# Order of the level-0 products and PSUM evacuation for the first token block, `l0(0, 0)`, in a four-layer Strassen–Winograd kernel

A Trainium2 kernel in Tile, reviewed for correctness before it was run.

## The reference

~~~python
import numpy as np
import jax
import jax.numpy as jnp
def _softmax(x, axis=-1):
    return jax.nn.softmax(x, axis=axis)
def _gelu(x):
    return jax.nn.gelu(x, approximate=True)
def _silu(x):
    return jax.nn.silu(x)
def _sigmoid(x):
    return jax.nn.sigmoid(x)
def _layernorm(x, axis=-1, eps=1e-05):
    m = jnp.mean(x, axis=axis, keepdims=True)
    v = jnp.var(x, axis=axis, keepdims=True)
    return (x - m) / jnp.sqrt(v + eps)
def _scatter_add(tgt, idx, src, axis=0):
    return tgt.at[idx].add(src)
def _segment_sum(src, seg, n):
    return jax.ops.segment_sum(src, seg, n)
kernel_name = 'mk_cond_resid_d4_seqx_r4_c98ce7'
def setup_inputs(seed: int=0):
    np.random.seed(seed)
    _w = jnp.asarray
    def _rec_inputs():
        import jax
        import jax.numpy as jnp
        _rk = jax.random.key(seed)
        x = -7.109e-05 + 0.9999 * jax.random.normal(jax.random.fold_in(_rk, 1), (32, 64, 1024), jnp.float32)
        _lenS = 64 - jax.random.randint(jax.random.fold_in(_rk, 7), (32,), 0, max(1, 64 // 4) + 1, jnp.int32)
        _lenS2 = 64 - jax.random.randint(jax.random.fold_in(_rk, 8), (32,), 0, max(1, 64 // 4) + 1, jnp.int32)
        itok_B_0_15 = jax.random.randint(jax.random.fold_in(_rk, 11), (32,), 0, 16, jnp.int32)
        itok_B_0_2 = jax.random.randint(jax.random.fold_in(_rk, 12), (32,), 0, 3, jnp.int32)
        itok_B_0_7 = jax.random.randint(jax.random.fold_in(_rk, 13), (32,), 0, 8, jnp.int32)
        return (x, itok_B_0_15, itok_B_0_2, itok_B_0_7)
    x, itok_B_0_15, itok_B_0_2, itok_B_0_7 = _rec_inputs()
    def _L0_cond_setup():
        import jax, jax.numpy as jnp
        import numpy as np
        B, C, T = (64, 64, 1024)
        S, D = (16, 64)
        key = jax.random.key(seed)
        k1, k2, k3 = jax.random.split(key, 3)
        x = jax.random.normal(k1, (B, C, T), dtype=jnp.float32)
        condition = jax.random.randint(k2, (B,), 0, S, dtype=jnp.int64)
        bound = float(np.sqrt(6.0 / C))
        weights = jax.random.uniform(k3, (S, C, D), dtype=jnp.float32, minval=-bound, maxval=bound)
        return {'x': x, 'condition': condition, 'weights': weights}
    _L0_cond_all = _L0_cond_setup()
    _L0_cond_in = {k: v for k, v in _L0_cond_all.items() if k in ('weights',)}
    del _L0_cond_all
    def _L1_cond_setup():
        import jax, jax.numpy as jnp
        import numpy as np
        SCALING = 16.0 / 16
        key = jax.random.key(seed)
        k1, k2, k3, k4, k5 = jax.random.split(key, 5)
        B, S, D_IN, D_OUT, R, N_ADPT = (8, 512, 1024, 1024, 16, 16)
        x = jax.random.normal(k1, (B, S, D_IN), dtype=jnp.float32)
        adapter_indices = jax.random.randint(k2, (B,), 0, N_ADPT, dtype=jnp.int32)
        W = jax.random.normal(k3, (D_IN, D_OUT), dtype=jnp.float32) * 0.02
        lora_A = jax.random.normal(k4, (N_ADPT, D_IN, R), dtype=jnp.float32) * 0.02
        lora_B = jax.random.normal(k5, (N_ADPT, R, D_OUT), dtype=jnp.float32) * 0.02
        return {'x': x, 'adapter_indices': adapter_indices, 'W': W, 'lora_A': lora_A, 'lora_B': lora_B}
    _L1_cond_all = _L1_cond_setup()
    _L1_cond_in = {k: v for k, v in _L1_cond_all.items() if k in ('W', 'lora_A', 'lora_B')}
    del _L1_cond_all
    def _L2_cond_setup():
        import jax, jax.numpy as jnp
        import numpy as np
        B, S, D_IN, D_OUT = (4, 512, 1024, 1024)
        R, NUM_LABELERS = (32, 5)
        LORA_SCALING = 16 / 32
        key = jax.random.key(seed)
        k1, k2, k3, k4, k5 = jax.random.split(key, 5)
        x = jax.random.normal(k1, (B, S, D_IN), dtype=jnp.float32)
        labeler_index = jax.random.randint(k2, (B,), 0, NUM_LABELERS, dtype=jnp.int64)
        W = jax.random.normal(k3, (D_OUT, D_IN), dtype=jnp.float32) * 0.02
        lora_A = jax.random.normal(k4, (NUM_LABELERS, D_IN, R), dtype=jnp.float32) * 0.02
        lora_B_w = jax.random.normal(k5, (D_OUT, R), dtype=jnp.float32) * 0.02
        return {'x': x, 'labeler_index': labeler_index, 'W': W, 'lora_A': lora_A, 'lora_B_w': lora_B_w}
    _L2_cond_all = _L2_cond_setup()
    _L2_cond_in = {k: v for k, v in _L2_cond_all.items() if k in ('W', 'lora_A', 'lora_B_w')}
    del _L2_cond_all
    def _L3_cond_setup():
        import jax, jax.numpy as jnp
        import numpy as np
        TOP_K = 2
        LANG_BIAS = 5.0
        SCALING = 32.0 / 16.0
        LANGUAGE_PAD_ID = -1
        key = jax.random.key(seed)
        ks = jax.random.split(key, 6)
        B, T, D, O, E, R = (4, 512, 1024, 1024, 8, 16)
        x = jax.random.normal(ks[0], (B, T, D), dtype=jnp.float32)
        language_ids = jax.random.randint(ks[1], (B,), 0, E).astype(jnp.int64)
        W = jax.random.normal(ks[2], (O, D), dtype=jnp.float32) * (1.0 / np.sqrt(D))
        Wr = jax.random.normal(ks[3], (E, D), dtype=jnp.float32) * (1.0 / np.sqrt(D))
        A = jax.random.normal(ks[4], (E, R, D), dtype=jnp.float32) * (1.0 / np.sqrt(D))
        Bm = jax.random.normal(ks[5], (O, R), dtype=jnp.float32) * 0.0
        Bm = jnp.broadcast_to(Bm, (E, O, R)) + jax.random.normal(ks[5], (E, O, R), dtype=jnp.float32) * 0.02
        return {'x': x, 'language_ids': language_ids, 'W': W, 'Wr': Wr, 'A': A, 'B': Bm}
    _L3_cond_all = _L3_cond_setup()
    _L3_cond_in = {k: v for k, v in _L3_cond_all.items() if k in ('W', 'Wr', 'A', 'B')}
    del _L3_cond_all
    return {'x': x, 'itok_B_0_15': itok_B_0_15, 'itok_B_0_2': itok_B_0_2, 'itok_B_0_7': itok_B_0_7, 'L0_cond_weights': _L0_cond_in['weights'], 'L1_cond_W': _L1_cond_in['W'], 'L1_cond_lora_A': _L1_cond_in['lora_A'], 'L1_cond_lora_B': _L1_cond_in['lora_B'], 'L2_cond_W': _L2_cond_in['W'], 'L2_cond_lora_A': _L2_cond_in['lora_A'], 'L2_cond_lora_B_w': _L2_cond_in['lora_B_w'], 'L3_cond_W': _L3_cond_in['W'], 'L3_cond_Wr': _L3_cond_in['Wr'], 'L3_cond_A': _L3_cond_in['A'], 'L3_cond_B': _L3_cond_in['B']}
def reference(x, itok_B_0_15, itok_B_0_2, itok_B_0_7, L0_cond_weights, L1_cond_W, L1_cond_lora_A, L1_cond_lora_B, L2_cond_W, L2_cond_lora_A, L2_cond_lora_B_w, L3_cond_W, L3_cond_Wr, L3_cond_A, L3_cond_B):
    import jax
    import jax.numpy as jnp
    def _L0_cond_ref(x, condition, weights):
        import jax, jax.numpy as jnp
        import numpy as np
        B, C, T = (64, 64, 1024)
        S, D = (16, 64)
        W = weights[condition]
        return jnp.einsum('bct,bcd->bdt', x, W)
    def _L1_cond_ref(x, adapter_indices, W, lora_A, lora_B):
        import jax, jax.numpy as jnp
        import numpy as np
        SCALING = 16.0 / 16
        base_out = jnp.einsum('bsi,io->bso', x, W)
        A = lora_A[adapter_indices]
        Bm = lora_B[adapter_indices]
        xr = jnp.einsum('bsi,bir->bsr', x, A)
        lora_out = jnp.einsum('bsr,bro->bso', xr, Bm)
        return base_out + lora_out * SCALING
    def _L2_cond_ref(x, labeler_index, W, lora_A, lora_B_w):
        import jax, jax.numpy as jnp
        import numpy as np
        B, S, D_IN, D_OUT = (4, 512, 1024, 1024)
        R, NUM_LABELERS = (32, 5)
        LORA_SCALING = 16 / 32
        base = jnp.einsum('bsi,oi->bso', x, W)
        labelers_A = lora_A[labeler_index]
        low = jnp.einsum('bsi,bir->bsr', x, labelers_A)
        delta = jnp.einsum('bsr,or->bso', low, lora_B_w) * LORA_SCALING
        return base + delta
    def _L3_cond_ref(x, language_ids, W, Wr, A, B):
        import jax, jax.numpy as jnp
        import numpy as np
        TOP_K = 2
        LANG_BIAS = 5.0
        SCALING = 32.0 / 16.0
        LANGUAGE_PAD_ID = -1
        base = jnp.einsum('btd,od->bto', x, W)
        E = Wr.shape[0]
        logits = jnp.einsum('btd,ed->bte', x.astype(jnp.float32), Wr.astype(jnp.float32))
        expert_targets = language_ids
        valid = expert_targets >= 0
        tgt = jnp.where(valid, expert_targets, 0)
        bias = jax.nn.one_hot(tgt, E, dtype=logits.dtype) * LANG_BIAS
        bias = jnp.where(valid[:, None], bias, 0.0)
        logits = logits + bias[:, None, :]
        topw, topi = jax.lax.top_k(logits, TOP_K)
        weights = jax.nn.softmax(topw, axis=-1)
        gates = jnp.sum(jax.nn.one_hot(topi, E, dtype=weights.dtype) * weights[..., None], axis=-2)
        gates = gates.astype(x.dtype)
        h = jnp.einsum('btd,erd->bter', x, A)
        lora_out = jnp.einsum('bter,bte,eor->bto', h, gates, B)
        return base + SCALING * lora_out
    x = x + _L0_cond_ref(x, itok_B_0_15, L0_cond_weights)
    x = x + _L1_cond_ref(x, itok_B_0_15, L1_cond_W, L1_cond_lora_A, L1_cond_lora_B)
    x = x + _L2_cond_ref(x, itok_B_0_2, L2_cond_W, L2_cond_lora_A, L2_cond_lora_B_w)
    x = x + _L3_cond_ref(x, itok_B_0_7, L3_cond_W, L3_cond_Wr, L3_cond_A, L3_cond_B)
    return x
_drawn_inputs = setup_inputs
def setup_inputs(seed=0):
    import zlib
    import numpy as np
    out = dict(_drawn_inputs(seed))
    spreads = {}
    factors = {'L2_cond_lora_A': 2.927, 'L2_cond_lora_B_w': 2.919}
    for name, (base, spread) in spreads.items():
        noise = np.random.default_rng([zlib.crc32(name.encode()), seed]).standard_normal(out[name].shape)
        drawn = base * np.exp(spread * noise) if base else spread * noise
        out[name] = jnp.asarray(drawn.astype(out[name].dtype))
    for name, factor in factors.items():
        out[name] = (out[name] * factor).astype(out[name].dtype)
    return out
~~~

## The kernel before

This version deadlocked:

~~~text
DeadlockException: Deadlock detected!
Tile w0_2_2676 (needed by I-2677, InstMemset from kernel.py::136) is waiting for a slot of tag 'w0' of pool 'gath' (bufs=2); all of that tag's slots are held by w0_0_104, w0_1_301.
Tile A11_1_844 (needed by I-845, InstDMACopy from kernel.py::85) is waiting for a slot of tag 'A11' of pool 'raw' (bufs=1); all of that tag's slots are held by A11_0_158.
Tile A12_1_1287 (needed by I-1288, InstDMACopy from kernel.py::85) is waiting for a slot of tag 'A12' of pool 'raw' (bufs=1); all of that tag's slots are held by A12_0_178.
Tile xx_0_0_3_195 (needed by I-196, InstActivation from kernel.py::70) is waiting for a slot of tag 'tp' of pool 'part' (bufs=3); all of that tag's slots are held by xx_0_0_0_148, xx_0_0_1_153, xx_0_0_2_175.
Tile x_0_1_3_345 (needed by I-346, InstDMACopy from kernel.py::148) is waiting for a slot of tag 'st' of pool 'stage' (bufs=4); all of that tag's slots are held by x_0_0_3_156, x_0_1_0_339, x_0_1_1_341, x_0_1_2_343.
If the tiles on a line above must be live at the same time, raise bufs= for their tag or give some of them another tag.
  line 618, in kernel: with tile.TileContext(nc, schedule_with_timeline_sim=True) as tc:
~~~

~~~python
from contextlib import ExitStack, nullcontext
import concourse.bass as bass
import concourse.tile as tile
from concourse import mybir
from concourse._compat import with_exitstack
from concourse.masks import make_identity
F32 = mybir.dt.float32
F16 = mybir.dt.float16
I32 = mybir.dt.int32
U32 = mybir.dt.uint32
AF = mybir.ActivationFunctionType
ALU = mybir.AluOpType
PSUM = bass.MemoryType.PSUM
P = 128
D = 1024
KC = D // P
NB = 4
HB = 512
HALVES = 2
E, R3 = 8, 16
R1, R2 = 16, 32
HC = E * R3 + E
SX = 16.0
SW = 256.0
POOL_LOW = True
STEPS = ("P1", "P2", "P6", "P7", "P4", "P5", "P3")
@with_exitstack
def kernel_body(ctx: ExitStack, tc, x, idx, cst, w0, wts, a1, b1, a2, b2, a3, b3, out):
    nc = tc.nc
    pool = lambda name, bufs, **kw: ctx.enter_context(tc.tile_pool(name=name, bufs=bufs, **kw))
    const = pool("const", 1)
    raw = pool("raw", 1)
    state = pool("state", 7)
    wring = pool("wring", 2)
    tring = pool("tring", 6)
    stage = pool("stage", 4)
    part = pool("part", 3)
    gat = pool("gath", 1)
    small = pool("small", 2)
    psum = pool("psum", 8, space=PSUM)
    def bank(shape, dtype, name):
        return psum.tile(shape, dtype, tag="b", name=name)
    def block(name):
        return state.tile([P, 4, HB], F32, tag="x", name=name)
    ident = const.tile([P, P], F16, name="ident")
    make_identity(nc, ident)
    idx_sb = const.tile([P, 128], I32, name="idx_sb")
    nc.sync.dma_start(idx_sb, idx)
    cst_sb = const.tile([P, 208], F32, name="cst_sb")
    nc.sync.dma_start(cst_sb, cst)
    eye64 = cst_sb[:, 0:64]
    own1 = const.tile([P, P], F16, name="own1")
    nc.vector.tensor_copy(own1, cst_sb[:, 64:192])
    own1 = own1.rearrange("p (j n) -> p j n", j=1).to_broadcast([P, NB, P])
    own2 = cst_sb[:, 192:194]
    iota8 = cst_sb[:, 200:208]
    offs = const.tile([P, 96], I32, name="offs")
    for lo, hi, rows, col in ((0, 16, 64, 112), (48, 64, 16, 113)):
        nc.vector.tensor_scalar(offs[:, lo:hi], idx_sb[:, lo:hi], rows, None, ALU.mult)
        nc.vector.tensor_tensor(
            offs[:, lo:hi], offs[:, lo:hi], idx_sb[:, col : col + 1].to_broadcast([P, hi - lo]), ALU.add)
    bias = const.tile([P, 16, E], F32, name="bias")
    last_split = [None]
    def hold(dma, until):
        if until is not None:
            how = mybir.DependencyInfo(mybir.DependencyClass.Sync, mybir.DependencyReason.DATA)
            tc.add_manual_dep(dma.ins, until.ins.name, how, reason="loads in the order of need")
        return dma
    def split(src, hi, lo, scale):
        first = nc.scalar.activation(hi, src, AF.Copy, scale=scale)
        nc.vector.scalar_tensor_tensor(lo, src, scale, hi, ALU.mult, ALU.subtract)
        last_split[0] = first
        return first
    def gather(dst, src, col):
        return nc.gpsimd.indirect_dma_start(
            out=dst, out_offset=None, in_=src,
            in_offset=bass.IndirectOffsetOnAxis(ap=offs[:, col : col + 1], axis=0),
        )
    raws = {}
    PIECES = [slice(0, 2 * HB), slice(2 * HB, 4 * HB)]
    def load_raw(ph, name, after=None):
        lam = ph % 3
        i, j = int(name[1]) - 1, int(name[2]) - 1
        t = raw.tile([P, 4 * HB], F32, tag=name, name=f"{name}_{ph}")
        hold(nc.sync.dma_start(t, wts[lam, i * 2 + j]), after)
        if lam == 2 and i == j:
            for k in range(4):
                d = t[:, k * (HB + P) : k * (HB + P) + P]
                nc.gpsimd.tensor_tensor(d, d, ident, ALU.add)
        raws[name] = t
    def sums(ph):
        A11, A12, A21, A22 = (raws[n] for n in ("A11", "A12", "A21", "A22"))
        res = []
        for n, p in enumerate(PIECES):
            nc.gpsimd.tensor_tensor(A11[:, p], A11[:, p], A21[:, p], ALU.subtract)
            s = part.tile([P, 2 * HB], F32, tag="tp", name=f"s2_{ph}_{n}")
            nc.gpsimd.tensor_tensor(s, A22[:, p], A11[:, p], ALU.subtract)
            nc.gpsimd.tensor_tensor(A12[:, p], A12[:, p], s, ALU.subtract)
            res.append(s)
        return res
    def prep_w(g):
        if g >= 6 * len(STEPS):
            return
        ph, st = g // len(STEPS), STEPS[g % len(STEPS)]
        blk = wring.tile([P, 2, 4 * HB], F16, tag="w", name=f"w_{ph}_{st}")
        if st == "P6":
            src = sums(ph)
        else:
            t = raws[{"P1": "A11", "P2": "A12", "P7": "A11", "P4": "A22", "P5": "A21", "P3": "A12"}[st]]
            src = [t[:, p] for p in PIECES]
        for n, p in enumerate(PIECES):
            if st == "P5":
                nc.gpsimd.tensor_tensor(src[n], src[n], raws["A22"][:, p], ALU.add)
            split(src[n], blk[:, 0, p], blk[:, 1, p], -SW if st == "P4" else SW)
        wblk[g] = blk
        if ph < 5:
            for name in {"P7": ("A11",), "P5": ("A22", "A21"), "P3": ("A12",)}.get(st, ()):
                load_raw(ph + 1, name)
    wblk = {}
    X = [[None, None], [None, None]]
    def hl_tile(name):
        return tring.tile([P, 2, 4, HB], F16, tag="t", name=name)
    def split_block(src, name, pool_low=False):
        t = hl_tile(name)
        for p in range(2):
            k = slice(2 * p, 2 * p + 2)
            if pool_low:
                nc.scalar.copy(t[:, 0, k, :], src[:, k, :])
                nc.gpsimd.tensor_tensor(t[:, 1, k, :], src[:, k, :], t[:, 0, k, :], ALU.subtract)
            else:
                split(src[:, k, :], t[:, 0, k, :], t[:, 1, k, :], 1.0)
        return t
    def load_w0(H, q, after=None):
        s = H * 2 + q
        b = gat.tile([P, 2, NB, P], F16, tag="w0", name=f"w0_{s}", bufs=2)
        nc.gpsimd.memset(b, 0.0)
        for j in range(NB):
            g = gat.tile([P, 64], F32, tag="g0", name=f"g0_{s}_{j}", bufs=NB)
            hold(gather(g, w0, s * NB + j), after)
            nc.vector.scalar_tensor_tensor(g, g, SW, eye64, ALU.mult, ALU.add)
            for h in range(2):
                r = slice(h * 64, h * 64 + 64)
                nc.vector.tensor_copy(b[r, 0, j, r], g[r])
                nc.vector.tensor_tensor(b[r, 1, j, r], g[r], b[r, 0, j, r], ALU.subtract)
        return b
    def load_x(H, q, j, after=None):
        t = stage.tile([P, D], F32, tag="st", name=f"x_{H}_{q}_{j}")
        hold(nc.sync.dma_start(t, x[H * 8 + q * 4 + j]), after)
        return t
    def l0_loads(H, q, n=NB, after=None):
        return load_w0(H, q, after), {j: load_x(H, q, j) for j in range(n)}
    def l0(H, q, loaded, halves):
        w, xs = loaded
        for i in range(2):
            X[i][q] = block(f"x{i}{q}_{H}")
        goal, xx, ps = [X[0][q], X[1][q]], {}, {}
        def split_x(j):
            xx[j] = part.tile([P, 2, D], F16, tag="tp", name=f"xx_{H}_{q}_{j}")
            return split(xs[j], xx[j][:, 0], xx[j][:, 1], SX)
        def product(j, i):
            p = ps[j, i] = bank([P, 4, P], F32, f"l0_{H}_{q}_{j}_{i}")
            for k in range(4):
                kk = slice((i * 4 + k) * P, (i * 4 + k + 1) * P)
                nc.tensor.matmul(p[:, k, :], xx[j][:, 0, kk], w[:, 0, j, :], start=True, stop=False)
                nc.tensor.matmul(p[:, k, :], xx[j][:, 0, kk], w[:, 1, j, :], start=False, stop=False)
                nc.tensor.matmul(p[:, k, :], xx[j][:, 1, kk], w[:, 0, j, :], start=False, stop=True)
        def take_halves(j, i):
            no = slice(j * P, (j + 1) * P)
            split(ps[j, i], halves[i][:, 0, :, no], halves[i][:, 1, :, no], 1.0 / SW)
        def take(j, i):
            nc.scalar.activation(goal[i][:, :, j * P : (j + 1) * P], ps[j, i], AF.Copy, scale=1.0 / SW)
        def step(j):
            split_x(j)
            for i in range(2):
                product(j, i)
                if halves is not None:
                    take_halves(j, i)
                take(j, i)
        if (H, q) != (0, 0):
            return [lambda j=j: step(j) for j in range(NB)]
        for j in range(NB + 1):
            if j < NB:
                at = split_x(j)
            if j < 2:
                xs[j + 2] = load_x(H, q, j + 2, after=at)
            if j == 1:
                load_raw(0, "A11", after=at)
            if j == 2:
                load_raw(0, "A12", after=at)
            if j > 0:
                product(j - 1, 0)
                take_halves(j - 1, 0)
            if j == 3:
                prep_w(0)
        for j in range(NB):
            product(j, 1)
            take_halves(j, 1)
        for j in range(NB):
            take(j, 0)
            take(j, 1)
    chosen = []
    def load_a(H, q, src, rank, col, lab, after=None):
        n = KC * rank
        t = tring.tile([P, 2 * NB * KC, 2 * R2], F16, tag="t", name=f"{lab}_{H}_{q}")
        per = D // n
        for b0 in range(0, 2 * NB, per):
            g = stage.tile([P, D], F32, tag="st", name=f"{lab}f_{H}_{q}_{b0}")
            for b in range(per):
                c = col + (H * 2 + q) * 2 * NB + b0 + b
                with tc.issue_after(chosen[-8].ins) if len(chosen) >= 8 else nullcontext():
                    v = nc.sync.value_load(idx_sb[0:1, c : c + 1], min_val=0, max_val=src.shape[0] - 1)
                    chosen.append(nc.sync.dma_start(
                        g[:, b * n : (b + 1) * n], src[bass.ds(v, 1)].rearrange("b p c -> p (b c)")))
                hold(chosen[-1], after)
            gv = g.rearrange("p (c r) -> p c r", r=rank)
            c = slice(b0 * KC, (b0 + per) * KC)
            split(gv, t[:, c, 0:rank], t[:, c, rank : 2 * rank], SW)
        return t.rearrange("p (b k) r -> p b k r", k=KC)
    def load_b1(H, q, after=None):
        all_ = tring.tile([P, NB, D], F16, tag="t", name=f"b1_{H}_{q}")
        for j in range(NB):
            g = stage.tile([P, D], F32, tag="st", name=f"b1f_{H}_{q}_{j}")
            hold(gather(g, b1, 48 + (H * 2 + q) * NB + j), after)
            t = all_[:, j, :]
            nc.scalar.activation(t, g, AF.Copy, scale=SW)
            nc.vector.scalar_tensor_tensor(t[64:128], g[64:128], SW, t[64:128], ALU.mult, ALU.subtract)
        return all_
    def stack(lab, m):
        st = small.tile([P, NB, P], F16, tag="stk", name=f"stk{lab}", bufs=1)
        v = st.rearrange("p j (a h r) -> p j a h r", a=2, h=2)
        mb = m.rearrange("p j (a r) -> p j a r", a=1).to_broadcast([P, NB, 2, 32])
        nc.vector.tensor_copy(v[:, :, :, 0, :], mb)
        nc.vector.tensor_tensor(v[:, :, :, 1, :], mb, v[:, :, :, 0, :], ALU.subtract)
        return st
    def turn(lab, st, own=None):
        pt = bank([P, NB, P], F16, f"tr{lab}")
        for j in range(NB):
            nc.tensor.transpose(pt[:, j, :], st[:, j, :], ident)
        t = small.tile([P, NB, P], F16, tag="stT", name=f"stT{lab}")
        if own is None:
            nc.vector.tensor_copy(t, pt)
        else:
            nc.vector.tensor_tensor(t, pt, own, ALU.mult)
        return t
    def operand(k, ts):
        return ts[k // 4], k % 4
    def down1_low(H, q, ts, a):
        lab = f"a{H}{q}"
        ps = bank([P, NB, 64], F32, f"dn{lab}")
        for j in range(NB):
            n = slice(j * P, (j + 1) * P)
            o = ps[:, j, :].rearrange("p (b r) -> p b r", b=2)
            for k in range(KC):
                t, kc = operand(k, ts)
                ab = a[:, 2 * j : 2 * j + 2, k, 0 : 2 * R1]
                last = k == KC - 1
                both = lambda **f: nc.tensor.matmul(o, t[:, 0, kc, n], ab, **f)
                one = lambda **f: nc.tensor.matmul(o[:, :, 0:R1], t[:, 1, kc, n], ab[:, :, 0:R1], **f)
                if k == 0:
                    both(start=True, stop=False)
                    one(start=False, stop=False)
                else:
                    one(start=False, stop=False)
                    both(start=False, stop=last)
        pv = ps.rearrange("p j (b h r) -> p (j b) h r", b=2, h=2)
        u = small.tile([P, NB, 32], F32, tag="u", name=f"u{lab}", bufs=1)
        uv = u.rearrange("p j (b r) -> p (j b) r", b=2)
        nc.scalar.activation(uv, pv[:, :, 1, :], AF.Copy, scale=1.0 / SW)
        m = small.tile([P, NB, 32], F32, tag="m", name=f"m{lab}", bufs=1)
        mv = m.rearrange("p j (b r) -> p (j b) r", b=2)
        nc.vector.scalar_tensor_tensor(mv, pv[:, :, 0, :], 1.0 / SW, uv, ALU.mult, ALU.add)
        return stack(lab, m)
    def down2_low(H, q, ts, a):
        lab = f"b{H}{q}"
        ps = bank([P, NB, 64], F32, f"dn{lab}")
        for j in range(NB):
            n = slice(j * P, (j + 1) * P)
            o = ps[:, j, :].rearrange("p (b r) -> p b r", b=2)
            for k in range(KC):
                t, kc = operand(k, ts)
                ah = a[:, 2 * j : 2 * j + 2, k, 0:R2]
                al = a[:, 2 * j : 2 * j + 2, k, R2 : 2 * R2]
                nc.tensor.matmul(o, t[:, 0, kc, n], ah, start=(k == 0), stop=False)
                nc.tensor.matmul(o, t[:, 0, kc, n], al, start=False, stop=False)
                nc.tensor.matmul(o, t[:, 1, kc, n], ah, start=False, stop=(k == KC - 1))
        u = small.tile([P, NB, 32], F32, tag="u", name=f"u{lab}", bufs=1)
        nc.vector.tensor_scalar(u, ps[:, :, 32:64], own2[:, 1:2], None, ALU.mult)
        m = small.tile([P, NB, 32], F32, tag="m", name=f"m{lab}", bufs=1)
        nc.vector.scalar_tensor_tensor(m, ps[:, :, 0:32], own2[:, 0:1], u, ALU.mult, ALU.add)
        return stack(lab, m)
    def router(H, q, j, ts):
        blk = (H * 2 + q) * NB + j
        n = slice(j * P, (j + 1) * P)
        ps = bank([P, HC], F32, f"r_{blk}")
        for k in range(KC):
            t, kc = operand(k, ts)
            nc.tensor.matmul(ps, t[:, 0, kc, n], a3s[:, 0, k, :], start=(k == 0), stop=False)
            nc.tensor.matmul(ps, t[:, 0, kc, n], a3s[:, 1, k, :], start=False, stop=False)
            nc.tensor.matmul(ps, t[:, 1, kc, n], a3s[:, 0, k, :], start=False, stop=(k == KC - 1))
        lg = small.tile([P, E], F32, tag="lg", name=f"lg_{blk}")
        nc.vector.scalar_tensor_tensor(lg, ps[:, P:HC], 1.0 / (SX * SW), bias[:, blk, :], ALU.mult, ALU.add)
        mx = small.tile([P, 8], F32, tag="mx", name=f"mx_{blk}")
        nc.vector.max(out=mx, in_=lg)
        mi = small.tile([P, 8], U32, tag="mi", name=f"mi_{blk}")
        nc.vector.max_index(out=mi, in_max=mx, in_values=lg)
        mf = small.tile([P, 2], F32, tag="mf", name=f"mf_{blk}")
        nc.vector.tensor_copy(mf, mi[:, 0:2])
        ex = small.tile([P, 2], F32, tag="ex", name=f"ex_{blk}")
        nc.vector.tensor_scalar(ex, mx[:, 0:2], mx[:, 0:1], None, ALU.subtract)
        nc.scalar.activation(ex, ex, AF.Exp)
        sm = small.tile([P, 1], F32, tag="sm1", name=f"sm_{blk}")
        nc.vector.tensor_tensor(sm, ex[:, 0:1], ex[:, 1:2], ALU.add)
        nc.vector.reciprocal(sm, sm)
        wt = small.tile([P, 2], F32, tag="wt", name=f"wt_{blk}")
        nc.vector.tensor_scalar(wt, ex, sm, 2.0 / SW, ALU.mult, ALU.mult)
        g1 = small.tile([P, E], F32, tag="g1", name=f"g1_{blk}")
        nc.vector.tensor_scalar(g1, iota8, mf[:, 0:1], wt[:, 0:1], ALU.is_equal, ALU.mult)
        g2 = small.tile([P, E], F32, tag="g2", name=f"g2_{blk}")
        nc.vector.tensor_scalar(g2, iota8, mf[:, 1:2], wt[:, 1:2], ALU.is_equal, ALU.mult)
        nc.vector.tensor_tensor(g1, g1, g2, ALU.add)
        hg = small.tile([P, E, R3], F32, tag="hg", name=f"hg_{blk}")
        nc.vector.tensor_tensor(
            hg, ps[:, 0:P].rearrange("p (e r) -> p e r", e=E),
            g1.rearrange("p (e r) -> p e r", r=1).to_broadcast([P, E, R3]), ALU.mult)
        st = small.tile([P, 2, P], F16, tag="st3", name=f"st3_{blk}", bufs=4)
        hgf = hg.rearrange("p e r -> p (e r)")
        nc.vector.tensor_copy(st[:, 0, :], hgf)
        nc.vector.tensor_tensor(st[:, 1, :], hgf, st[:, 0, :], ALU.subtract)
        return st
    def router_turn(H, q, sts):
        res = []
        for j, st in enumerate(sts):
            blk = (H * 2 + q) * NB + j
            pt = bank([P, 2, P], F16, f"tr3_{blk}")
            for h in range(2):
                nc.tensor.transpose(pt[:, h, :], st[:, h, :], ident)
            t = small.tile([P, 2, P], F16, tag="gT", name=f"gT_{blk}", bufs=4)
            nc.vector.tensor_copy(t, pt)
            res.append(t)
        return res
    def phase(ph, b_ops, avec0, bvec0, at):
        H, lam = ph // 3, ph % 3
        s = 1.0 / SW if lam < 2 else 1.0 / (SX * SW)
        g0 = ph * len(STEPS)
        B11, B21 = b_ops
        ops = {"P1": B11, "P2": B21}
        low, ups, avec, bvec = {}, {}, {0: avec0, 1: None}, {0: bvec0}
        def lora_down(q, ts):
            if lam == 2:
                low[q] = []
                return [lambda j=j: low[q].append(router(H, q, j, ts)) for j in range(NB)]
            return [lambda: low.update({q: (down1_low, down2_low)[lam](H, q, ts, avec[q])})]
        def lora_turn(q):
            ups[q] = router_turn(H, q, low[q]) if lam == 2 else turn(f"{lam}{H}{q}", low[q], own1 if lam == 0 else None)
        def lora_up(ps, i, q, u, last=False):
            f = dict(start=False, stop=last, skip_group_check=True)
            c = slice(i * HB + u * P, i * HB + (u + 1) * P)
            if lam == 0:
                for j in range(NB):
                    nc.tensor.matmul(ps[:, j * P : (j + 1) * P], bvec[q][:, j, c], ups[q][:, j, :], **f)
            elif lam == 1:
                nc.tensor.matmul(ps, b2st[:, c], ups[q].rearrange("p j n -> p (j n)"), **f)
            else:
                c = slice(i * HB, (i + 1) * HB)
                t = ups[q][u]
                f["stop"] = False
                nc.tensor.matmul(ps, t[:, 0, :], b3s[:, 0, c], **f)
                nc.tensor.matmul(ps, t[:, 0, :], b3s[:, 1, c], **f)
                f["stop"] = last
                nc.tensor.matmul(ps, t[:, 1, :], b3s[:, 0, c], **f)
        def unit(ps, step, u, start, lora=None):
            w = wblk[g0 + STEPS.index(step)].rearrange("p h (k o) -> p h k o", k=4)
            t = ops[step]
            c = slice(u * P, (u + 1) * P)
            todo = [(a, b, k) for k in range(4) for a, b in ((0, 0), (0, 1), (1, 0))]
            def product(n):
                a, b, k = todo[n]
                f = dict(start=start and n == 0, stop=n == len(todo) - 1, skip_group_check=not start)
                if lam < 2:
                    nc.tensor.matmul(ps, w[:, a, k, c], t[:, b, k, :], **f)
                else:
                    nc.tensor.matmul(ps, t[:, a, k, c], w[:, b, k, :], **f)
            def close():
                lora_up(ps, *lora, u)
                product(len(todo) - 1)
            for n in range(len(todo) - (lora is not None)):
                product(n)
            return close
        def mm(step, u):
            return bank([P, HB], F32, f"{step}_{ph}_{u}")
        def done(t, i, q, u):
            if lam == 2:
                blk = (H * 2 + q) * NB + u
                nc.sync.dma_start(out[blk, :, i * HB : (i + 1) * HB], t[:, u, :])
        stt = nc.vector.scalar_tensor_tensor
        x11, x12, x21, x22 = X[0][0], X[0][1], X[1][0], X[1][1]
        def add(t, u, ps, base=None):
            base = t if base is None else base
            stt(t[:, u, :], ps, s, base[:, u, :], ALU.mult, ALU.add)
        def copy(t, u, ps):
            nc.scalar.activation(t[:, u, :], ps, AF.Copy, scale=s)
        def copied(name, ps, u, kept={}):
            if u % 2 == 0:
                kept[name] = part.tile([P, 2, HB], F32, tag="tp", name=f"{name}_{ph}_{u}")
            copy(kept[name], u % 2, ps)
            return kept[name][:, u % 2, :]
        prep_w(g0 + 1)
        pa = [mm("P1", u) for u in range(4)]
        c11 = block(f"c11_{ph}")
        todo = at("P1") + lora_down(0, (B11, B21))
        for u in range(4):
            unit(pa[u], "P1", u, True)
            if lam < 2:
                add(c11, u, pa[u], x11)
            else:
                copy(c11, u, pa[u])
            if len(todo) > 3 - u:
                todo.pop(0)()
        while todo:
            todo.pop(0)()
        x12, x22 = X[0][1], X[1][1]
        T1 = block(f"t1_{ph}")
        T4 = block(f"t4_{ph}")
        ops["P6"] = hl_tile(f"T2_{ph}")
        for p in range(2):
            k = slice(2 * p, 2 * p + 2)
            nc.vector.tensor_tensor(T1[:, k, :], x12[:, k, :], x11[:, k, :], ALU.subtract)
            T2 = part.tile([P, 2, HB], F32, tag="tp", name=f"T2f_{ph}_{p}")
            nc.vector.tensor_tensor(T2, x22[:, k, :], T1[:, k, :], ALU.subtract)
            split(T2, ops["P6"][:, 0, k, :], ops["P6"][:, 1, k, :], 1.0)
            nc.gpsimd.tensor_tensor(T4[:, k, :], T2, x21[:, k, :], ALU.subtract)
        prep_w(g0 + 2)
        at("P2")
        pb, close = [None] * 4, [None] * 4
        def closed(u):
            close[u]()
            add(c11, u, pb[u])
            done(c11, 0, 0, u)
        for u in range(4):
            pb[u] = mm("P2", u)
            close[u] = unit(pb[u], "P2", u, True, lora=(0, 0))
            if u == 1:
                lora_turn(0)
            if u > 1:
                closed(u - 2)
        closed(2)
        closed(3)
        ops["P7"] = hl_tile(f"T3_{ph}")
        for p in range(2):
            k = slice(2 * p, 2 * p + 2)
            T3 = part.tile([P, 2, HB], F32, tag="tp", name=f"T3f_{ph}_{p}")
            nc.gpsimd.tensor_tensor(T3, x22[:, k, :], x12[:, k, :], ALU.subtract)
            split(T3, ops["P7"][:, 0, k, :], ops["P7"][:, 1, k, :], 1.0)
        prep_w(g0 + 3)
        B12 = split_block(x12, f"B12_{ph}", POOL_LOW)
        ops["P3"] = B22 = split_block(x22, f"B22_{ph}")
        if avec[1] is None and lam < 2:
            avec[1] = fetch_a(ph, 1)
        c12, c21, c22 = (x12, x21, x22) if lam < 2 else (block(f"c{n}_{ph}") for n in ("12", "21", "22"))
        for u in range(4):
            unit(pa[u], "P6", u, False)
            if lam < 2:
                nc.gpsimd.tensor_tensor(c12[:, u, :], c12[:, u, :], copied("u2", pa[u], u), ALU.add)
            else:
                copy(c12, u, pa[u])
        prep_w(g0 + 4)
        todo = lora_down(1, (B12, B22))
        for u in range(4):
            unit(pa[u], "P7", u, False)
            if lam < 2:
                nc.gpsimd.tensor_tensor(c21[:, u, :], c21[:, u, :], copied("u3", pa[u], u), ALU.add)
            else:
                copy(c21, u, pa[u])
            if todo:
                todo.pop(0)()
        ops["P4"] = split_block(T4, f"T4_{ph}")
        X[0][0], X[1][0], X[0][1], X[1][1] = c11, c21, c12, c22
        prep_w(g0 + 5)
        todo = at("P4")
        ops["P5"] = split_block(T1, f"T1_{ph}")
        if lam == 0:
            bvec[1] = load_b1(H, 1)
        for u in range(4):
            pd = mm("P4", u)
            close = unit(pd, "P4", u, True, lora=(1, 0))
            if u == 0:
                lora_turn(1)
            close()
            add(c21, u, pd)
            done(c21, 1, 0, u)
            lora_up(pa[u], 1, 1, u, last=True)
            if lam < 2:
                add(c22, u, pa[u])
            else:
                copy(c22, u, pa[u])
            if todo:
                todo.pop(0)()
        prep_w(g0 + 6)
        todo = at("P5")
        pe = [mm("P5", u) for u in range(4)]
        for u in range(4):
            unit(pe[u], "P5", u, True)
            add(c22, u, pe[u])
            done(c22, 1, 1, u)
            if todo:
                todo.pop(0)()
        prep_w(g0 + 7)
        for u in range(4):
            unit(pe[u], "P3", u, False, lora=(0, 1))()
            add(c12, u, pe[u])
            done(c12, 0, 1, u)
    def fetch_a(ph, q, after=None):
        if ph % 3 == 0:
            return load_a(ph // 3, q, a1, R1, 16, "a1", after)
        if ph % 3 == 1:
            return load_a(ph // 3, q, a2, R2, 64, "a2", after)
    def first_ops(H):
        return hl_tile(f"B11_{H * 3}"), hl_tile(f"B21_{H * 3}")
    nxt = {"ops": first_ops(0)}
    l0(0, 0, l0_loads(0, 0, 2), nxt["ops"])
    at = last_split[0]
    second = l0_loads(0, 1)
    nxt["a"] = fetch_a(0, 0, at)
    load_raw(0, "A21", at)
    load_raw(0, "A22", at)
    nxt["b"] = load_b1(0, 0, at)
    b2st = const.tile([P, D], F16, name="b2st")
    b3s = const.tile([P, 2, D], F16, name="b3s")
    a3s = const.tile([P, 2, KC, HC], F16, name="a3s")
    def load_lora_b2():
        g = stage.tile([P, D], F32, tag="st", name="b2f")
        nc.sync.dma_start(g, b2)
        nc.scalar.activation(b2st, g, AF.Copy, scale=SW)
        nc.vector.scalar_tensor_tensor(b2st[64:128], g[64:128], SW, b2st[64:128], ALU.mult, ALU.subtract)
    def load_last_lora():
        g = stage.tile([P, D], F32, tag="st", name="b3f")
        nc.scalar.dma_start(g, b3)
        split(g, b3s[:, 0, :], b3s[:, 1, :], SW)
        for h in range(2):
            g = stage.tile([P, KC // 2 * HC], F32, tag="st", name=f"a3f_{h}")
            kk = slice(h * KC // 2, (h + 1) * KC // 2)
            nc.scalar.dma_start(g, a3[:, kk, :].rearrange("p k c -> p (k c)"))
            gv = g.rearrange("p (k c) -> p k c", c=HC)
            split(gv, a3s[:, 0, kk, :], a3s[:, 1, kk, :], SW)
        lang = const.tile([P, 16], F32, name="lang")
        nc.vector.tensor_copy(lang, idx_sb[:, 96:112])
        for j in range(16):
            nc.vector.tensor_scalar(bias[:, j, :], iota8, lang[:, j : j + 1], 5.0, ALU.is_equal, ALU.mult)
    for ph in range(6):
        def at(where):
            if where == "P1" and ph == 0:
                return l0(0, 1, second, None)
            if where == "P2" and ph == 1:
                load_last_lora()
            if where == "P2" and ph == 2:
                nxt["x"] = l0_loads(1, 0, after=last_split[0])
            if where == "P4" and ph == 0:
                load_lora_b2()
            if where == "P4" and ph == 2:
                nxt["ops"] = first_ops(1)
                steps = l0(1, 0, nxt["x"], nxt["ops"])
                nxt["a"] = fetch_a(3, 0)
                return steps
            if where == "P5" and ph < 5:
                if ph % 3 < 2:
                    nxt["ops"] = split_block(X[0][0], f"B11_{ph + 1}"), split_block(X[1][0], f"B21_{ph + 1}")
                    nxt["a"], nxt["b"] = fetch_a(ph + 1, 0), None
                else:
                    steps = l0(1, 1, l0_loads(1, 1, after=last_split[0]), None)
                    nxt["b"] = load_b1(1, 0)
                    return steps
            return []
        phase(ph, nxt["ops"], nxt["a"], nxt["b"], at)
def _constants():
    import numpy as np
    p = np.arange(128)
    c = np.zeros((128, 208), np.float32)
    c[p, p % 64] = SW
    half = p // 64
    c[:, 64:192] = ((p // 16 % 2)[:, None] == half[None, :])
    c[:, 192] = (half == 0) * 0.5 / SW
    c[:, 193] = (half == 1) * 0.5 / SW
    c[:, 200:208] = np.arange(8)
    return c
def kernel(x, itok_B_0_15, itok_B_0_2, itok_B_0_7, L0_cond_weights, L1_cond_W, L1_cond_lora_A, L1_cond_lora_B,
           L2_cond_W, L2_cond_lora_A, L2_cond_lora_B_w, L3_cond_W, L3_cond_Wr, L3_cond_A, L3_cond_B):
    import numpy as np
    import concourse.bacc as bacc
    from concourse.bass_utils import run_bass_kernel_spmd
    i15, i2, i7 = (np.asarray(a).astype(np.int32) for a in (itok_B_0_15, itok_B_0_2, itok_B_0_7))
    pair = lambda i: np.repeat(i.reshape(16, 2).T, 64, axis=0)
    every = lambda i: np.broadcast_to(i[None, :], (128, 32))
    quad = lambda i: np.tile(np.repeat(i.reshape(16, 2).T, 16, axis=0), (4, 1))
    p = np.arange(128, dtype=np.int32)[:, None]
    pad = np.concatenate([p % 64, p % 16] * 8, axis=1)
    idx = np.concatenate([pair(i15), every(i15), quad(i15), every(i2), pair(i7), pad], axis=1)
    f = lambda a: np.asarray(a)
    blocks = lambda w: w.reshape(2, 4, 128, 2, 512).transpose(3, 0, 2, 1, 4).reshape(4, 128, 2048)
    down = lambda a, n, r: a.reshape(n, 8, 128, r).transpose(0, 2, 1, 3).reshape(n * 128, 8 * r)
    a3 = np.concatenate([f(L3_cond_A).reshape(128, 1024), f(L3_cond_Wr)], axis=0)
    arrays = {
        "x": f(x).reshape(16, 128, 1024),
        "idx": idx,
        "cst": _constants(),
        "w0": f(L0_cond_weights).reshape(16 * 64, 64),
        "wts": np.stack([blocks(f(L1_cond_W)), blocks(f(L2_cond_W).T), blocks(f(L3_cond_W).T)]),
        "a1": down(f(L1_cond_lora_A), 16, 16).reshape(16, 128, 128),
        "b1": f(L1_cond_lora_B).reshape(256, 1024),
        "a2": down(f(L2_cond_lora_A), 5, 32).reshape(5, 128, 256),
        "b2": np.tile(f(L2_cond_lora_B_w).T, (4, 1)),
        "a3": a3.T.reshape(8, 128, 136).transpose(1, 0, 2),
        "b3": f(L3_cond_B).transpose(0, 2, 1).reshape(128, 1024),
    }
    arrays = {f"in_{k}": np.ascontiguousarray(v) for k, v in arrays.items()}
    nc = bacc.Bacc("TRN2", target_bir_lowering=False, num_devices=1)
    args = [nc.dram_tensor(k, v.shape, mybir.dt.from_np(v.dtype), kind="ExternalInput").ap() for k, v in arrays.items()]
    out = nc.dram_tensor("out_0", (16, 128, 1024), F32, kind="ExternalOutput").ap()
    with tile.TileContext(nc, schedule_with_timeline_sim=True) as tc:
        kernel_body(tc, *args, out)
    r = run_bass_kernel_spmd(nc, [arrays], core_ids=[0])
    return np.asarray(r.results[0]["out_0"]).reshape(32, 64, 1024)
~~~

## The change

The first token block has its own pipelined path. It splits `x` into fp16 halves, multiplies by the block-diagonal level-0 weights, and writes the fp16 operands for phase 0 before the fp32 state. The change issues both feature halves of a block's product together, so each `xx` tile is finished one trip after it is made. Evacuation order stays the same: first-half operands, second-half operands, then the fp32 copies. The aim is to clear the slot deadlock while keeping early operands for P1.

~~~diff
--- before.py
+++ after.py
@@ -188,13 +188,13 @@
             if j == 2:
                 load_raw(0, "A12", after=at)
             if j > 0:
                 product(j - 1, 0)
+                product(j - 1, 1)
                 take_halves(j - 1, 0)
             if j == 3:
                 prep_w(0)
         for j in range(NB):
-            product(j, 1)
             take_halves(j, 1)
         for j in range(NB):
             take(j, 0)
             take(j, 1)
~~~

## The check

The check is the build for the chip, then a run in the instruction-level simulator with its race detector on. The run must end, and the outputs must be finite and agree with the reference within bounds. The ways it can end:

A. it passes
B. a data race: two accesses to the same memory (SBUF, PSUM or DRAM) that nothing orders, a PSUM bank conflict among them
C. a semaphore race: a wait that different increments can meet, or an increment or clear that is not ordered with a wait and can change what the wait sees
D. deadlock or hang: instructions wait on each other for ever, whether the build finds the cycle, the simulator stops, or the run times out
E. NaN or inf turns up in an output or on the way
F. wrong values: finite, but they differ from the reference by more than the check allows
G. a read of memory that was never written or still holds another tile's data, or an access out of bounds
H. the build refuses the kernel: no space, an operand or instruction that the hardware rules do not allow, or a check of the builder such as low-precision accumulation
I. the chip stops the program with an error

## The review, before the run

**The old cycle.** `xx[j]` lives in tag `tp` with three slots. Previously every `xx[j]` was read again by `product(j, 1)` in the second loop. `xx_0_0_3` therefore needed `xx_0_0_0` released, which needed `product(0, 1)`. That product's bank comes after `l0_0_0_3_0` in tag `b`, and `l0_0_0_3_0` needs `xx_0_0_3`. The other lines of the report (`w0`, `st`, `A11`, `A12`) are work waiting behind this cycle.

**After the change.** `split_x(j)` runs on trip j and both products of j run on trip j+1, so two `xx` tiles are live at most. At j=3, `xx_0_0_0` has had its last reader at j=1. `x_0_0_3` and `w0_0` are then freed as well.

**PSUM.** The new order is (0,0), (0,1), …, (3,0), (3,1). That is eight tiles, all live until the closing `take` calls, against `psum = pool("psum", 8, ...)`. No PSUM tile precedes them. `pa[0]` comes after the takes, and those need only `x00_0` and `x10_0` out of seven state slots. The Trainium skill's page "PSUM — Partial Sum Buffer" gives eight 2 KiB banks, and each tile fills exactly one. Each k group closes before the next `start=True`, so clearing written-bits loses nothing.

**Other tags, counted in program order.**
- `x`: x11, x21, c11, x12, x22, T1 and T4 make seven of seven; later phases need no more.
- `t`: b1, T2, T3, B12, B22 and a1 make six of six before P6. Phase 2 P4 has B22, T4, a1, T1, B11_3 and B21_3, also six. `b1_1_0` comes after T4 dies.
- `w`: two of two, since each `prep_w` follows the last use of the block two steps back.
- `b` later: four `pa`, three `pb` and at most one turn bank.
- Raw tags reload only after their last `prep_w` reader.

**Places that need reordering.**
- `st`: `x_0_1_0..3` fill all four slots ahead of `a1f_0_0_0`. They are freed by `split_x` in `l0(0, 1)`, which needs neither a1 nor b1. The same holds for `a1f_1_0_0` and `b1f_1_0_*` in phase 2.
- `gT`, the place that deserves the least trust: `lora_turn(1)` at P4 u=0 wants new tiles while all four q=0 tiles are live. `close()` for u=0 allocates nothing and frees `gT_q0_0`. The copy then frees one transpose bank, and `pd0` and `pa[0]` follow. With pa1–3 and three transpose banks held, two banks remain for the `l0` step and then `pd1`. It advances one u at a time.

**Held loads.** Every `hold` and `issue_after` points at an earlier instruction. `at = last_split[0]` after `l0` is still the split in `take_halves(3, 1)`.

**Races.** Operand slices are written per (j, i) and do not overlap. In each split, VectorE reads `hi` after ScalarE writes it. Matmuls moved earlier write their own banks, and all ordering is generated from tile accesses.

**Uninitialised reads.** `w0` tiles are memset before their diagonal blocks are filled. `load_a` for rank 16 fills columns 0:32 and only those are read. All of `halves` is written before P1.

**Space.** The pools sum to about 212,544 bytes per partition against about 212,800 (about 208 KiB). This is tight but untouched by the change.

**Numerics.** State carries a factor of 16 and weights 256. The final scale is 1/(SX·SW), and `add` uses 1/SW for the first two layers. The Winograd sums S1–S4, T1–T4 and the negated P4 agree with the accumulation order. Layer 3 adds the identity to A11 and A22, so its outputs need no base. Three-term fp16 splits keep near-fp32 accuracy, and top-2 ties are the only sensitive point. The change reorders whole products and alters no sum.

Chances: A 0.82, B 0.03, C 0.01, D 0.06, E 0.01, F 0.03, G 0.01, H 0.02, I 0.01.

Forecast: A

## The result

The version passed the check.

## Why

**The moved line removes the cycle.** The earlier try decides this. Its report says `xx_0_0_3_195`, needed by an `InstActivation`, waits for tag `tp` (`bufs=3`), held by `xx_0_0_0_148`, `xx_0_0_1_153` and `xx_0_0_2_175`.

In code order, the waiter is `split_x(3)`, on trip j=3 of the first loop. The holder `xx_0_0_0` is written earlier, on trip j=0. Its last reader was `product(0, 1)` in the second loop, which comes after the waiter.

That reader could not be scheduled ahead. It opens a new tile in PSUM tag `b`, and tiles of one tag are first written in code order. Its bank came behind `l0_0_0_3_0`, which `product(3, 0)` writes from `xx_0_0_3`. So `split_x(3)` waited for `product(0, 1)`, which waited for `product(3, 0)`, which waited for `split_x(3)`. The report gives the slots; the bank-order link is inferred from the code.

With `product(j - 1, 1)` beside `product(j - 1, 0)`, both readers of `xx_0_0_0` run on trip j=1, and both readers of `xx_0_0_1` on trip j=2. By `split_x(3)`, `xx_0_0_0` has no reader left. In code order at most two of these tiles are live against three slots.

**The other report lines fit as consequences.** `x_0_1_3_345` waited for a slot that `x_0_0_3_156` holds, and `split_x(3)` reads that tile. `w0_0_104` is read by the products of this block. `A11_0_158` and `A12_0_178` are released only by later weight preparation.

**PSUM.** Eight `l0` tiles stay live in code order until `take(j, 0)` and `take(j, 1)`, against `psum = pool("psum", 8, space=PSUM)`. Each is `[P, 4, P]` in fp32, which is 2 KiB or one bank. The first tile of P1 is written after the takes, and these need only two of seven `state` slots.

**Order of access.** `product(j - 1, 1)` writes a different bank from the one `take_halves(j - 1, 0)` reads. Inside `split`, VectorE reads `hi`, which ScalarE writes, so their two reads of one bank are ordered. The halves written for i=0 and i=1 are separate tiles, and both are complete in code before P1 reads them.

**Values.** Each product is the same sequence of matmuls into its own tile. Within a bank, one k group finishes before the next `start=True`. The move changes no sum. `last_split[0]` after `l0(0, 0)` is still the split in `take_halves(3, 1)`, so the later holds point where they did.

**Slips that would bring the fault back (not run).** Adding the new line but leaving `product(j, 1)` in the second loop would restore a late reader of every `xx` tile, and the same cycle. A fourth `tp` slot, one remedy the report offers, is not such a slip, but by the review's count it does not fit: it costs 4,096 bytes per partition, and that count leaves only a few hundred.

**Not settled.** The pass does not show how near later tags come to stalling, above all `gT` at P4 of layer 3, nor how large the numerical margin is. No run separates the secondary report lines from the main cycle.

## On a chip

No run on a chip is shown, so speed and real engine overlap are open. The Trainium skill's page "PSUM — Partial Sum Buffer" says the hardware does not arbitrate two engines on one bank and quadrant but raises an error. The ordering of evacuations against matmuls that the race detector accepted must therefore also hold on silicon.

## The review in hindsight

The forecast was right. The deciding step was to find why the old second-loop reader could not overtake: "That product's bank comes after `l0_0_0_3_0` in tag `b`, and `l0_0_0_3_0` needs `xx_0_0_3`." It then recounted the new order: "two `xx` tiles are live at most". That showed the cause removed, not just the reported symptom moved elsewhere.

One count is loose. "four `pa`, three `pb` and at most one turn bank" holds for layers 1 and 2, where `turn` opens one tile. In layer 3, `router_turn` opens four `tr3` tiles in P2 while four `pa` and two `pb` are held, so ten tiles compete for eight banks. It is safe because each `tr3` tile is copied at once into one of four free `gT` slots and its bank rotates. The review worked out this kind of rotation for P4 but not for P2.

## What to carry to other kernels

When a slot deadlock names a tile, find its last reader in code order and ask what keeps that reader from running early. It may be the first-write order of a different tag, which the report need not list. Moving the last reader ahead of the allocation that waits can cure such a cycle without another buffer. After the move, recount the live tiles of every tag the moved work opens, PSUM banks included.
